# A change to a kernel

A Trainium2 kernel in raw Bass. Each change is traced through the code before it is run; then its result is given, and at the end why.

## The inputs

The reference program's inputs, by name, type and shape:

~~~text
x: float32 [2, 512, 128]
cond_1024: float32 [2, 128]
mask_BxS_bk0: bool [2, 512]
L0_cond_wi: float32 [128, 128]
L0_cond_ni: float32 [128]
L0_cond_wf: float32 [128, 128]
L0_cond_nf: float32 [128]
L0_cond_wg: float32 [128, 128]
L0_cond_ng: float32 [128]
L0_cond_wo: float32 [128, 128]
L0_cond_no_: float32 [128]
L0_cond_gn: float32 [128]
L0_cond_wm1: float32 [1024, 128]
L0_cond_nm1: float32 [128]
L0_cond_wm2: float32 [128, 512]
L0_cond_nm2: float32 [512]
L0_cond_wa0: float32 [128, 128]
L0_cond_na0: float32 [128]
L0_cond_wa1: float32 [1152, 128]
L0_cond_na1: float32 [128]
L0_cond_wa2: float32 [128, 576]
L0_cond_na2: float32 [576]
L0_cond_wa3: float32 [768, 128]
L0_cond_ba3: float32 [768]
L0_cond_na3: float32 [128]
L0_cond_wr: float32 [768]
L0_cond_wa4: float32 [768, 768]
L0_cond_ba4: float32 [768]
L0_cond_na4: float32 [768]
L1_cond_w_qkv: float32 [128, 384]
L1_cond_w_proj: float32 [128, 128]
L1_cond_b_proj: float32 [128]
L1_cond_w_fc1: float32 [128, 512]
L1_cond_b_fc1: float32 [512]
L1_cond_w_fc2: float32 [512, 128]
L1_cond_b_fc2: float32 [128]
L1_cond_w_ada: float32 [128, 768]
L1_cond_b_ada: float32 [768]
L2_cond_ada_w: float32 [128, 384]
L2_cond_ada_b: float32 [384]
L2_cond_ssm_w1: float32 [128, 128]
L2_cond_ssm_b1: float32 [128]
L2_cond_ssm_w2: float32 [128, 128]
L2_cond_ssm_b2: float32 [128]
L2_cond_bwd_w1: float32 [128, 128]
L2_cond_bwd_b1: float32 [128]
L2_cond_bwd_w2: float32 [128, 128]
L2_cond_bwd_b2: float32 [128]
L2_cond_ffada_w: float32 [128, 384]
L2_cond_ffada_b: float32 [384]
L2_cond_ff_w1: float32 [128, 256]
L2_cond_ff_b1: float32 [256]
L2_cond_ff_w2: float32 [256, 128]
L2_cond_ff_b2: float32 [128]
L3_cond_Wqkv: float32 [128, 384]
L3_cond_Wproj: float32 [128, 128]
L3_cond_bproj: float32 [128]
L3_cond_W1: float32 [128, 512]
L3_cond_b1: float32 [512]
L3_cond_W2: float32 [512, 128]
L3_cond_b2: float32 [128]
L3_cond_g1: float32 [128]
L3_cond_be1: float32 [128]
L3_cond_g2: float32 [128]
L3_cond_be2: float32 [128]
L3_cond_Wada: float32 [128, 768]
L3_cond_bada: float32 [768]
~~~

## The kernel

This version passes the check below. Parts that the changes do not touch are left out, as marked.

~~~python
# ... lines 1 to 7 stand in the diff
B, S, D = 2, 512, 128
TB = S // 128
NH, HD = 16, D // 16
HG = 4
ADA = 576
ADC = 5
OUT6 = 6 * D
MAGIC = 12582912.0
SCALE = float(HD) ** -0.5
NEG = -1.0e30
NP = NH // 2
# ... lines 19 to 21 left out
ZERO_PLACE, MAX_PLACE = 3, 7
MPARTS = 4
WA_N = (D, 2 * ADA, ADC * D, OUT6, 6 * OUT6)
WA_AT = (0, D, D + 2 * ADA, D + 2 * ADA + ADC * D, D + 2 * ADA + ADC * D + OUT6)
# ... lines 26 to 31 stand in the diff
ROWA_N = 4032
ATT_W = {"ada": 0, "qkv": 768, "proj": 1152, "fc1": 1280, "fc2": 1792}
ATT_WN = 2304
L2_W = {"ada": 0, "w1": 768, "w2": 1024, "f1": 1280, "f2": 1536}
L2_WN = 1792
COL = {"ada1": 0, "ada2": 4, "ada3": 8, "b1_1": 12, "b1_2a": 16, "b1_2f": 18, "b1_3": 20, "g1": 24, "be1": 25, "g2": 26, "be2": 27, "c": 28}
COL_N = 30
ROWG_N = 13 * D
def build(nc, x_in, out, wa_in, w0_in, w1_in, w2_in, w3_in, row0_in, rowa_in, rowg_in, col_in, mask_in, c_in, ident_in,
          cmask_in, inv_in, sel_in, fill_in):
    with ExitStack() as ctx:
        def sb(name, shape, dt=F32):
            return ctx.enter_context(nc.sbuf_tensor(name, shape, dt))
        sems = {}
        def sem(name):
            if name not in sems:
                sems[name] = ctx.enter_context(nc.semaphore(name))
            return sems[name]
        x_tok = sb("x_tok", [128, B * TB, D])
        xn = sb("xn", [128, B * TB, D])
# ... lines 52 to 55 left out
        def stack_of(a, qk, b, h, lo, hi):
            row = 64 * (h % 2)
            return stacks[row:row + 64, a, qk, b, h // 2, lo:hi]
        wf32 = big[:, :].bitcast(F32)
        NWA, NW0 = sum(WA_N), sum(W0_N)
        wa_f = wf32[:, 0:NWA]
        w0_f = wf32[:, NWA:NWA + NW0]
        at = NWA + NW0
        rowa = wf32[0:2, at:at + ROWA_N]
        cv, cq, csg = [wf32[0:2, at + ROWA_N + k * OUT6:at + ROWA_N + (k + 1) * OUT6] for k in range(3)]
# ... lines 66 to 71 stand in the diff
        row0 = sb("row0", [128, ROW0_N])
        rowg = sb("rowg", [128, ROWG_N])
        col = sb("col", [128, COL_N])
        maskb = sb("maskb", [128, B * TB], U8)
        maskf = sb("maskf", [128, B * TB])
        ident = sb("ident", [128, 128])
# ... lines 78 to 80 left out
        ones = sb("ones", [128, 128])
        half = sb("half", [128, 8])
        magic = sb("magic", [128, 2])
# ... lines 84 to 87 left out
        PS += [E[0][:, 0, :], E[0][:, 1, :], E[1][:, 0, :], E[1][:, 1, :]]
        PS += [ctx.enter_context(nc.psum_tensor(f"ps{i}", [128, 512], F32)) for i in range(6, 8)]
        bank = [p[:, :] for p in PS]
        st6 = sb("st6", [128, 8, 6])
# ... lines 92 to 98 stand in the diff
        cs = hT[0:2].rearrange("p b t -> p (b t)")[:, 0:OUT6]
        cst = sb("cst", [2, 8])
        cqT = sb("cqT", [128, 12], BF16)
        pbc = sb("pbc", [128, B, OUT6])
        mx = scr[:, 0:1024].rearrange("p (t d) -> p t d", d=D)
        vq = [scr[:, 1024 * (1 + m):1024 * (2 + m)].rearrange("p (t d) -> p t d", d=D) for m in range(3)]
        sg = [scr[:, 1024 * (4 + m):1024 * (5 + m)].rearrange("p (t d) -> p t d", d=D) for m in range(3)]
# ... lines 106 to 110 left out
        hu = scr[:, 1024:1024 + 4096].rearrange("p (t d) -> p t d", d=512)
        hv = scr[:, 5120:5120 + 4096].rearrange("p (t d) -> p t d", d=512)
# ... lines 113 to 115 left out
        modc = sb("modc", [128, 3, 4, B])
# ... lines 117 to 135 left out
        oT = scr[:, 8192:9216].rearrange("p (k t) -> p k t", k=2)
        rec = sb("rec", [128, 2, TB, HG])
        o_tok = xn[:, :, :].rearrange("p t (h e) -> p t h e", h=NH)
# ... lines 139 to 142 left out
            def link(ins):
                count[0] += 1
                ins.then_inc(sem(name), 1)
                eng.wait_ge(sem(name), count[0])
# ... lines 147 to 149 left out
        def bt(b):
            return slice(TB * b, TB * b + TB)
        def wide(ap, n=TB):
            return ap.rearrange("p (o k) -> p o k", o=1).broadcast_to([ap.shape[0], n, ap.shape[1]])
        def per_token(ap, k=D):
# ... lines 155 to 163 stand in the diff
                3: dict(w=w2, at=L2_W["f1"], n=2, bias=COL["b1_2f"], func=ACT.Gelu_apprx_tanh),
                5: dict(w=w3, at=ATT_W["fc1"], n=4, bias=COL["b1_3"], func=ACT.Gelu)}
        SEQ = ((0, "att", 1), (1, "mlp", 1), (2, "mlp", 2), (3, "mlp", 3), (4, "att", 3), (5, "mlp", 5))
# ... lines 167 to 179 left out
        EARLY = {52: "o_turn", 54: "proj", 60: "n_turn"}
        COPIED, MODULATED, NORMED = 54, 62, 57
        TURNS = [(n, b) for n, _, _ in SEQ for b in range(B) if b or n not in (1, 5)]
# ... lines 183 to 188 stand in the diff
            maxima = [("max", u, i) for u in range(8) for i in range(n)]
            at, slots = 0, [[]]
            def advance(to):
                nonlocal at
                while at < min(to, len(maxima)):
# ... lines 194 to 217 left out
        def _(sp):
            def load(dst, src, name):
                sp.dma_start(dst, src).then_inc(sem(name), 16)
# ... lines 221 to 233 stand in the diff
            load(rowg[:], rowg_in.broadcast_to([128, ROWG_N]), "ld_w123")
            load(w2[:], w2_in, "ld_w123")
            load(w3[:], w3_in, "ld_w123")
            load(maskb[:], mask_in, "ld_w123")
            sp.wait_ge(sem("tern"), len(PARTS))
            sp.wait_ge(sem("params_rows"), 2)
            zeros, ones_row = fill_in[0:1, :], fill_in[1:2, :]
            load(big[ZERO_PLACE::8, :], zeros.broadcast_to([16, 2 * NH * B * S]), "filled")
            load(big[MAX_PLACE + 8::16, :], zeros.broadcast_to([8, 2 * NH * B * S]), "filled")
            load(big[MAX_PLACE::16, :], ones_row.broadcast_to([8, 2 * NH * B * S]), "filled")
            for a, (layer, causal) in enumerate(((1, False), (3, True))):
                for b in range(B):
                    for part, made in enumerate(("hi", "mid", "split")):
                        for qk, pieces in enumerate((PIECES, PIECES_K)):
                            sp.wait_ge(sem(f"a{a}_{made}"), 2 * b + qk + 1)
                            for j in [j for j, piece in enumerate(pieces) if piece == part]:
                                sp.dma_start(stacks[PLACE[j]::8, a, qk, b], spl[:, qk, part, b, :]).then_inc(
# ... lines 251 to 256 left out
            pieces = [(b, i0, i1) for b in range(B) for _, i0, i1 in VALUE_BANKS[5, b]]
            for k, (b, i0, i1) in enumerate(pieces):
                sp.wait_ge(sem("x_done"), k + 1)
                sp.dma_start(out[b, i0 * 128:i1 * 128].rearrange("(t p) d -> p t d", p=128),
                             x_tok[:, TB * b + i0:TB * b + i1]).then_inc(sem("stored"), 16)
            sp.wait_ge(sem("stored"), 16 * len(pieces))
        @block.gpsimd
        def _(pool):
            link = chained(pool, "pool_chain")
            def inv_root(dst, src, wait, count, done, n):
                pool.wait_ge(sem(wait), count)
                nc.gpsimd.tensor_tensor(dst, src, half[0:src.shape[0], 0:n], ALU.pow).then_inc(sem(done), 1)
# ... lines 269 to 279 stand in the diff
                root("ms_a", b)
            GATED = ((w1, ATT_W["proj"], 1, 0, 0), (w1, ATT_W["fc2"], 4, 0, 1), (w2, L2_W["w2"], 2, 1, 0),
                     (w2, L2_W["f2"], 2, 1, 1), (w3, ATT_W["proj"], 1, 2, 0), (w3, ATT_W["fc2"], 4, 2, 1))
            def gated_weights(n):
# ... lines 284 to 287 left out
                if n == 2:
                    link(nc.gpsimd.tensor_tensor(rowg[:, 8 * D:9 * D], rowg[:, 8 * D:9 * D], rowg[:, 12 * D:13 * D], ALU.add))
                src = w[:, at:at + k * D].rearrange("p (c d) -> p c d", c=k)
                for b in (1, 0):
                    dst = wg1[:, WG1_AT[n]:WG1_AT[n] + k * D].rearrange("p (c d) -> p c d", c=k) if b else src
                    link(nc.gpsimd.tensor_tensor(dst, src, wide(gbc[:, layer, b, which], k), ALU.mult))
# ... lines 294 to 326 left out
            def add_bias(n, b):
                pool.wait_ge(sem("n_xn"), B * n + b + 1)
                nc.gpsimd.tensor_tensor(x_tok[:, bt(b)], x_tok[:, bt(b)], wide(gate_bias(n, b)),
                                        ALU.add).then_inc(sem("n_bias"), 1)
            def n_root(n, b):
                inv_root(rstd[:, bt(b)], var[:, bt(b)], "n_var", B * n + b + 1, "n_root", TB)
            for n, kind, layer in SEQ:
# ... lines 334 to 344 left out
                if kind == "att":
                    a = 0 if layer == 1 else 1
                    n_max = len(max_steps(layer == 3))
                    def max_parts(u):
                        m = nm[:, u % 2].rearrange("p (k r) -> p k r", k=2)
                        pool.wait_ge(sem(f"a{a}_max"), n_max * (u + 1))
                        part = [nm3[:, u % 2, :, i] for i in range(3)]
# ... lines 352 to 355 left out
                        nc.gpsimd.tensor_tensor(part[2], left, part[1],
                                                ALU.subtract).then_inc(sem(f"a{a}_nm3"), 1)
# ... lines 358 to 364 left out
                    if layer == 1:
                        for qk in range(2):
                            pool.wait_ge(sem(f"a{a}_mid"), 2 + qk + 1)
                            nc.gpsimd.tensor_tensor(spl[:, qk, 2, 1], resid[:, qk], spl[:, qk, 1, 1],
                                                    ALU.subtract).then_inc(sem(f"a{a}_split"), 1)
# ... lines 370 to 392 left out
        def _(dve):
            v = nc.vector
            link = chained(dve, "dve_chain")
            def ternary(j, w, at, n, to):
                for lo in range(0, n, 1152):
                    m = min(1152, n - lo)
                    src, dst = w[:, at + lo:at + lo + m], tern[:, to + lo:to + lo + m]
                    v.tensor_scalar(dst, src, wsc[:, j:j + 1], 0.5, ALU.mult, ALU.is_gt)
                    link(v.tensor_scalar(below[:, 0:m], src, wsc[:, j:j + 1], -0.5, ALU.mult, ALU.is_lt))
                    link(v.tensor_tensor(dst, dst, below[:, 0:m], ALU.subtract))
# ... lines 403 to 438 stand in the diff
            def half_stats(ts):
                for t in ts:
                    last = v.bn_stats(st6[:, t], x_tok[:, t])
                link(last)
                for t in ts:
                    last = v.bn_aggr(mv[:, t], st6[:, t])
                return last
            def norm_stats(b, eps, done, stats=True):
                if stats:
                    link(half_stats(tiles(b)))
                v.tensor_scalar(var[:, bt(b)], mv[:, bt(b), 1], eps, None, ALU.add).then_inc(sem(done), 1)
            def normed(b, wait, count):
                dve.wait_ge(sem(wait), count)
                for t in tiles(b):
                    last = v.tensor_scalar(xn[:, t], x_tok[:, t], mv[:, t, 0:1], rstd[:, t:t + 1],
                                           ALU.subtract, ALU.mult)
                return last
# ... lines 456 to 458 left out
            step = [0]
            def stats_rows(src, n, eps, fill, k):
                fill.pop(0)()
                dve.wait_ge(sem("c_ss"), k)
# ... lines 463 to 472 stand in the diff
                link(v.tensor_scalar(cst[:, 4:5], cst[:, 3:4], cst[:, 2:3], 1e-5, ALU.mult, ALU.max))
# ... lines 474 to 479 stand in the diff
                full = n // 128
                dve.wait_ge(sem("c_qT"), p)
                last = v.tensor_scalar(cqT[:, 0:2 * full], bank[0][:, 0:2 * full], MAGIC, None, ALU.subtract)
                if nch > full:
                    last = v.tensor_scalar(cqT[0:64, 2 * full:2 * nch], bank[0][0:64, 2 * full:2 * nch], MAGIC, None,
                                           ALU.subtract)
# ... lines 486 to 493 stand in the diff
                def f():
                    if b == 0:
# ... lines 496 to 540 stand in the diff
            link(last)
# ... lines 542 to 554 stand in the diff
                v.tensor_tensor(mx[:, bt(b)], mx[:, bt(b)], wide(rows[:, at:at + D]), ALU.add).then_inc(sem(done), 1)
            def mean_square(b, wait, src, n, eps, done):
                dve.wait_ge(sem(wait), b + 1)
                v.tensor_scalar(var[:, bt(b)], src, 1.0 / n, eps, ALU.mult, ALU.add).then_inc(sem(done), 1)
            def factors(b, m, j, r, done):
                s = bt(b)
                if isinstance(m, slice):
                    k = m.stop - m.start
                    r = r.rearrange("p (o t) -> p o t", o=1).broadcast_to([128, k, TB])
                    q127 = m127[:, j].rearrange("p (k o) -> p k o", o=1).broadcast_to([128, k, TB])
# ... lines 565 to 569 left out
                else:
                    v.tensor_scalar(q4[:, 4, m, s], q4[:, 1, m, s], m127[:, j:j + 1], None, ALU.mult)
                v.scalar_tensor_tensor(q4[:, 3, m, s], q4[:, 2, m, s], 127.0, r, ALU.mult, ALU.mult).then_inc(sem(done), 1)
            def amax(b, m, src):
                return v.tensor_reduce(q4[:, 0, m, bt(b)], src, AX.X, ALU.max, apply_absolute_value=True)
            def ints(b, m, wait, count, bk, done):
                dve.wait_ge(sem(wait), count)
                v.tensor_scalar(qT[:, m, b], bank[bk], MAGIC, None, ALU.subtract).then_inc(sem(done), 1)
# ... lines 578 to 600 left out
            def scan_input(b):
                dve.wait_ge(sem("sig_a"), b + 1)
                link(v.tensor_tensor(vq[0][:, bt(b)], vq[0][:, bt(b)], sg[0][:, bt(b)], ALU.mult))
                v.tensor_tensor(vq[0][:, bt(b)], vq[0][:, bt(b)], sg[1][:, bt(b)], ALU.mult).then_inc(sem("iv"), 1)
            def scan(b):
                dve.wait_ge(sem("fT"), b + 1)
                v.tensor_tensor_scan(oT[:, b], hT[:, b], bank[4 * b], 0.0, ALU.mult, ALU.add).then_inc(sem("scan"), 1)
            def gated_scan(b):
                dve.wait_ge(sem("o_tok"), b + 1)
                dve.wait_ge(sem("gg"), b + 1)
                v.tensor_tensor(vq[0][:, bt(b)], bank3(4 * b + 3), vq[2][:, bt(b)], ALU.mult).then_inc(sem("u_a"), 1)
# ... lines 612 to 615 left out
            def u_mean_square(b):
# ... lines 617 to 622 left out
                v.tensor_scalar(var[:, s], ssq[:, 2, s], 1.0 / D, 1e-8, ALU.mult, ALU.add).then_inc(sem("ms_u"), 1)
# ... lines 624 to 646 left out
            def h_mean_square(b):
# ... lines 648 to 652 left out
                v.tensor_scalar(var[:, s], ssq[:, 3, s], 1.0 / 512, 1e-8, ALU.mult, ALU.add).then_inc(sem("ms_h"), 1)
# ... lines 654 to 658 left out
            def h_ints(t):
# ... lines 660 to 662 left out
                v.tensor_scalar(hqT[:, t % 2], bank[t % 2], MAGIC, None, ALU.subtract).then_inc(sem("hqT"), 1)
# ... lines 664 to 670 left out
            def n_normed(n, b, centred=True):
                if not centred:
                    normed(b, "n_root", B * n + b + 1).then_inc(sem("n_xn"), 1)
# ... lines 674 to 678 left out
                v.tensor_tensor(xn[:, bt(b)], xn[:, bt(b)], per_token(rstd[:, bt(b)]), ALU.mult).then_inc(sem("n_xn"), 1)
            def less_high(a, b, qk):
# ... lines 681 to 684 left out
                v.tensor_tensor(resid[:, qk], bank[QK_BANKS[k]], spl[:, qk, 0, b], ALU.subtract).then_inc(sem(f"a{a}_r"), 1)
            def low(a, b, qk):
                dve.wait_ge(sem(f"a{a}_mid"), 2 * b + qk + 1)
                v.tensor_tensor(spl[:, qk, 2, b], resid[:, qk], spl[:, qk, 1, b], ALU.subtract).then_inc(sem(f"a{a}_split"), 1)
# ... lines 689 to 777 left out
            for n, kind, layer in SEQ:
                if kind == "att":
# ... lines 780 to 785 left out
                    for item, u, *step_ in (x for slot in schedule(len(steps)) for x in slot):
# ... lines 787 to 800 left out
                        src = bank[RING[ring % len(RING)]]
# ... lines 802 to 817 left out
                        elif item == "parts":
                            if u >= 2:
                                dve.wait_ge(sem(f"a{a}_mrow{u % 2}"), 16 * (u // 2))
                            v.tensor_copy(nmp[:, u % 2], src.bitcast(BF16)[0:64, 0:128]).then_inc(sem(f"a{a}_nmp"), 1)
                        elif item == "proj":
                            dve.wait_ge(sem("n_bias"), bias_no(n, u))
                            v.tensor_tensor(x_tok[:, bt(u)], x_tok[:, bt(u)], src.rearrange("p (t d) -> p t d", d=D),
                                            ALU.add).then_inc(sem(f"a{a}_x"), 1)
                            dve.wait_ge(sem(f"a{a}_x"), u + 1)
                            norm_stats(u, NORMS[n + 1][2], "n_var")
                        else:
                            b, g = u // 4, u % 4
                            src = src.rearrange("p (t h r) -> p t h r", t=TB, h=HG)
# ... lines 831 to 834 left out
                else:
                    for b in range(B):
                        if n != 2:
                            dve.wait_ge(sem("n_bias"), bias_no(n, b))
                        for bk, i0, i1 in VALUE_BANKS[n, b]:
# ... lines 840 to 850 left out
                            if n == 5:
                                dve.sem_inc(sem("x_done"), 1)
                            else:
                                last = half_stats(range(TB * b + i0, TB * b + i1))
# ... lines 855 to 858 left out
        def _(act):
            s_ = nc.scalar
# ... lines 861 to 863 left out
            s_.activation(cs[:, 0:D], crow[:], ACT.Silu).then_inc(sem("silu_c"), 1)
            s_.activation(cT[:], col[:, COL["c"]:COL["c"] + 2], ACT.Silu).then_inc(sem("silu_c"), 1)
            def squares(count, n):
                act.wait_ge(sem("c_src"), count)
                s_.activation(junk[0:2, 0:n] if n <= 512 else jrow[:, 0:n], cs[:, 0:n], ACT.Square,
                              accum_out=cst[:, 0:1]).then_inc(sem("c_ss"), 1)
                act.wait_ge(sem("c_ss"), count)
            jrow = pbc[0:2, 0, :]
            def magnitudes(j, src, to, n):
# ... lines 873 to 918 stand in the diff
                act.wait_ge(sem(wait), b + 1)
                for i, t in enumerate(tiles(b)):
                    last = s_.activation(junk[:, i * D:(i + 1) * D], src(b, i, t), ACT.Square, accum_out=ssq[:, k, t:t + 1])
                last.then_inc(sem(done), 1)
                act.wait_ge(sem(done), b + 1)
            def quantise(b, wait, count, src, m, dst, done):
                act.wait_ge(sem(wait), count)
                for t in tiles(b):
                    last = s_.activation(dst[:, t], src[:, t], ACT.Identity, bias=magic[:, 0:1], scale=q4[:, 3, m, t:t + 1])
                last.then_inc(sem(done), 1)
            def turned_ints(b, wait, bk, done):
                act.wait_ge(sem(wait), b + 1)
                s_.activation(qT[:, 0, b], bank[bk], ACT.Identity, bias=magic[:, 1:2]).then_inc(sem(done), 1)
            for b in range(B):
                row_squares(b, "mx_a", lambda b, i, t: mx[:, t], 0, "ss_a")
            for b in range(B):
                act.wait_ge(sem("pbc_rest"), b + 1)
                s_.copy(pbc[:, b, 2 * D:], bank[4 * b]).then_inc(sem("pbc_copied"), 1)
            table(ACT.Sigmoid)
            def gates_a(b):
# ... lines 939 to 941 left out
                s_.activation(sg[1][:, s], vq[1][:, s], ACT.Sigmoid, scale=-1.0).then_inc(sem("sig_a"), 1)
                s_.activation(mx[:, s], vq[1][:, s], ACT.Sigmoid).then_inc(sem("f"), 1)
                s_.activation(sg[2][:, s], vq[2][:, s], ACT.Sigmoid).then_inc(sem("sig_g"), 1)
            def scan_copy(b):
                act.wait_ge(sem("ifT"), b + 1)
                s_.copy(hT[:, b], bank[4 * b + 1]).then_inc(sem("fT"), 1)
# ... lines 948 to 952 left out
            def gate(t):
                act.wait_ge(sem("h_ps"), t + 1)
                s_.activation(hv[:, t], bank[2 + 2 * (t % 2)], ACT.Silu, scale=q4[:, 4, 0, t:t + 1]).then_inc(sem("h_sig"), 1)
            def hidden_squares(t):
# ... lines 957 to 959 left out
                s_.activation(junk[:, 0:512], hu[:, t], ACT.Square, accum_out=ssq[:, 3, t:t + 1]).then_inc(sem("ss_h"), 1)
            def quantised_hidden(t):
                act.wait_ge(sem("fac_h"), t // TB + 1)
                s_.activation(hv[:, t], hv[:, t], ACT.Identity, bias=magic[:, 0:1],
                              scale=q4[:, 3, 1, t:t + 1]).then_inc(sem("qm_h"), 1)
# ... lines 965 to 1011 left out
            def modulate(n, b, src, name, count):
                l, k, _ = NORMS[n]
# ... lines 1014 to 1016 left out
                s_.activation(hT[:, b], src, ACT.Identity, bias=modc[:, l - 1, k, b:b + 1],
                              scale=modc[:, l - 1, k + 1, b:b + 1]).then_inc(sem("n_hT"), 1)
            for n, kind, layer in SEQ:
                if kind == "att":
                    a, causal = (0, False) if layer == 1 else (1, True)
                    for b in range(B):
                        modulate(n, b, bank[TURN_BANK], "n_T", TURNS.index((n, b)) + 1)
                        for qk in range(2):
                            i = 2 * b + qk
                            act.wait_ge(sem(f"a{a}_qk"), i + 1)
                            s_.copy(spl[:, qk, 0, b], bank[QK_BANKS[i]]).then_inc(sem(f"a{a}_hi"), 1)
                        for qk in range(2):
                            i = 2 * b + qk
                            act.wait_ge(sem(f"a{a}_r"), i + 1)
                            s_.copy(spl[:, qk, 1, b], resid[:, qk]).then_inc(sem(f"a{a}_mid"), 1)
# ... lines 1032 to 1035 left out
                    def parts_out(u):
# ... lines 1037 to 1040 left out
                        s_.copy(nmp[:, u % 2], bank[RING[r % len(RING)]].bitcast(BF16)[0:64, 0:128]).then_inc(
                            sem(f"a{a}_nmp"), 1)
                    def unit_out(u):
# ... lines 1044 to 1046 left out
                        s_.copy(oT[:, u % 2], bank[6]).then_inc(sem(f"a{a}_pvs"), 1)
                    def turned_output(b):
                        r = ring_place(len(max_steps(causal)), ("o_turn", b))
                        act.wait_ge(sem(f"a{a}_ring"), r + 1)
                        s_.copy(hT[:, b], bank[RING[r % len(RING)]]).then_inc(sem(f"a{a}_oTs"), 1)
# ... lines 1052 to 1061 left out
                    for u in range(8):
                        for kt in range(TB):
                            q0 = 128 * kt if causal else 0
                            for p in range(2):
# ... lines 1066 to 1076 left out
                                s_.activation(P[:, kt % 2, 2 * p:2 * p + 2, q0:S], E[(e - 1) % 2][:, :, q0:S], ACT.Exp,
                                              scale=SCALE).then_inc(sem(f"a{a}_p"), 1)
# ... lines 1079 to 1083 left out
                else:
                    m = MLPS[n]
                    for b in range(B):
                        if (n, b) in TURNS:
                            modulate(n, b, bank[b], "n_T", TURNS.index((n, b)) + 1)
                        for c in range(m["n"]):
                            i = m["n"] * b + c
                            act.wait_ge(sem(f"n{n}_h"), i + 1)
                            s_.activation(hid[:, b, c], bank[2 + i % 4], m["func"],
                                          bias=col[:, m["bias"] + c:m["bias"] + c + 1]).then_inc(sem(f"n{n}_hid"), 1)
                    if n + 1 in MLPS and MLPS[n + 1]["func"] != m["func"]:
                        table(MLPS[n + 1]["func"])
        @block.tensor
        def _(pe):
# ... lines 1098 to 1112 stand in the diff
                    for c in range(nch):
                        r = min(128, n - 128 * c)
                        at = WA_AT[wj] + c * width + lo
                        last = t_.matmul(bank[bk][0:2, 0:m], cqT[0:r, 2 * c:2 * c + 2], tern[0:r, at:at + m],
                                         start=(c == 0), stop=(c == nch - 1))
                last.then_inc(sem("c_y"), 1)
            def keep_warm(bk, n, with_tern=True):
# ... lines 1120 to 1133 stand in the diff
                for k, part in enumerate((0, 1, 3, 4)):
                    t_.matmul(bank[6][:, 8 * l + 2 * k:8 * l + 2 * k + 2], w[:, part * D:(part + 1) * D], cT[:],
                              start=True, stop=True)
                for b in range(B):
                    for k, part in enumerate((2, 5)):
# ... lines 1139 to 1146 stand in the diff
                t_.matmul(bank[4 * b + 2][:, 0:2 * D], sel[:, b], cs[:, 0:2 * D], start=True, stop=True).then_inc(sem("pbc"), 1)
            for b in range(B):
                t_.matmul(bank[4 * b], sel[:, b], cs[:, 2 * D:OUT6], start=True, stop=True).then_inc(sem("pbc_rest"), 1)
            def turn(bk, src, b, done=None):
                for i, t in enumerate(tiles(b)):
                    last = t_.transpose(bank[bk][:, i * D:(i + 1) * D], src[:, t], ident[:])
                if done:
                    last.then_inc(sem(done), 1)
            def product(bk, m, b, j):
                at = NWA + W0_AT[j - 5]
                for i in range(TB):
# ... lines 1158 to 1164 stand in the diff
                    pe.wait_ge(sem("pbc_copied"), b + 1)
                pe.wait_ge(sem("qm_a"), 3 * b + m + 1)
                if m == 2:
# ... lines 1168 to 1173 stand in the diff
                product(4 * b + 2, 2, b, WG).then_inc(sem("y_a"), 1)
            def turn_if(b):
                pe.wait_ge(sem("iv"), b + 1)
# ... lines 1177 to 1179 left out
            def turn_scan(b):
                pe.wait_ge(sem("scan"), b + 1)
                for i in range(TB):
                    last = t_.transpose(bank[4 * b + 3][:, i * D:(i + 1) * D], oT[:, b, i * D:(i + 1) * D], ident[:])
# ... lines 1184 to 1319 left out
            for n, kind, layer in SEQ:
                if kind == "att":
# ... lines 1322 to 1339 left out
                    def consumed(r):
# ... lines 1341 to 1344 left out
                        pe.wait_ge(sem(f"a{a}_{name}"), kinds[:r + 1].count(kinds[r]))
# ... lines 1346 to 1491 left out
def kernel(**inputs):
# ... lines 1493 to 1532 left out
    arrays = {
# ... lines 1534 to 1538 left out
        "fill": np.stack([np.zeros(2 * NH * B * S), np.tile(np.repeat([0.0, 1.0], NP * B * S), 2)]).astype(ml_dtypes.bfloat16),
# ... lines 1540 to 1549 left out
~~~

## The check

Each version is built for the chip and then run in the instruction-level simulator with its race detector on. The run must end, and the outputs must be finite and agree with the reference within bounds. A version can fail by a data race, a semaphore race, a deadlock, NaN or inf, wrong values, a read of memory that it has not written, or a refusal by the build. The simulator fills memory that was never written with NaN and refuses most reads of bytes that still belong to an earlier tile.

## Change 1, to the kernel above

~~~diff
--- before.py
+++ after.py
@@ -1,7 +1,7 @@
 import concourse.bass as bass
 from concourse import mybir
 from contextlib import ExitStack
-F32, BF16, U8 = mybir.dt.float32, mybir.dt.bfloat16, mybir.dt.uint8
+F32, BF16, U8, I16 = mybir.dt.float32, mybir.dt.bfloat16, mybir.dt.uint8, mybir.dt.int16
 ACT = mybir.ActivationFunctionType
 ALU = mybir.AluOpType
 AX = mybir.AxisListType
@@ -26,6 +26,7 @@
 W0_N = (D, D, D, D, 8 * D, 4 * D)
 W0_AT = (0, D, 2 * D, 3 * D, 4 * D, 12 * D)
 WI, WF, WG, WO, WM1, WM2 = range(5, 11)
+WA4_PART = 6 * OUT6 // 3
 ROW0 = {"ni": 0, "nf": 128, "ng": 256, "no": 384, "gn": 512, "nm1": 640, "nm2": 768}
 ROW0_N = 1280
 ROWA = {"na0": 0, "na1": 128, "na2": 256, "na3": 832, "ba3": 960, "wr": 1728, "ba4": 2496, "na4": 3264}
@@ -66,6 +67,8 @@
         tern = sb("tern", [128, NWA + NW0], BF16)
         scr = sb("scr", [128, 9216], F32)
         below = scr[:, 0:OUT6 * 3].bitcast(BF16)
+        wa_int = scr[:, 2304:5888].bitcast(I16)
+        w0_int = scr[:, 8192:9216].bitcast(I16)
         w1 = sb("w1", [128, ATT_WN])
         w2 = sb("w2", [128, L2_WN])
         w3 = sb("w3", [128, ATT_WN])
@@ -92,7 +95,7 @@
         mv = sb("mv", [128, 8, 2])
         rstd = sb("rstd", [128, 8])
         var = sb("var", [128, 8])
-        absum = sb("absum", [128, 12])
+        absum = sb("absum", [128, 13])
         mean = sb("mean", [128, 11])
         wsc = sb("wsc", [128, 11])
         m127 = sb("m127", [128, 11])
@@ -155,9 +158,14 @@
             return ap.rearrange("p (t o) -> p t o", o=1).broadcast_to([128, ap.shape[1], k])
         def bank3(i):
             return bank[i].rearrange("p (t d) -> p t d", d=D)
-        PARTS = ([(4, wa_f, WA_AT[4] + i * 1152, 1152, WA_AT[4] + i * 1152) for i in range(4)]
+        PARTS = ([(j, wa_f, WA_AT[j], WA_N[j], WA_AT[j]) for j in (1, 2, 3)]
+                 + [(4, wa_f, WA_AT[4] + i * 1152, 1152, WA_AT[4] + i * 1152) for i in range(4)]
                  + [(5 + j, w0_f, W0_AT[j], W0_N[j], NWA + W0_AT[j]) for j in range(6)])
         LAYERS = {1: (w1, ATT_W), 2: (w2, L2_W), 3: (w3, ATT_W)}
+        def part_ints(i):
+            _, w, at, n, _ = PARTS[i]
+            ints, lo = (w0_int, at) if w is w0_f else (wa_int, at - WA_AT[1])
+            return ints[:, lo:lo + n]
         NORMS = [(1, 0, 1e-5), (1, 2, 1e-5), (2, 0, 1e-6), (2, 2, 1e-6), (3, 0, 1e-5), (3, 2, 1e-5)]
         MLPS = {1: dict(w=w1, at=ATT_W["fc1"], n=4, bias=COL["b1_1"], func=ACT.Gelu),
                 2: dict(w=w2, at=L2_W["w1"], n=2, bias=COL["b1_2a"], func=ACT.Gelu),
@@ -183,6 +191,7 @@
         VALUE_BANKS = {(n, b): ((6 + b, 0, TB // 2), (b, TB // 2, TB)) if b or n in (2, 3) else ((6 + b, 0, TB),)
                        for n in MLPS for b in range(B)}
         START_FILL = (8, 4)
+        TOTAL_BANK = {1: 7, 2: 6, 3: 7, 4: 7}
         TURN_BANK, QK_BANKS, V_BANKS = 4, (2, 3, 6, 2), (5, 3)
         RING = (0, 1, 7)
         def schedule(n):
@@ -221,13 +230,15 @@
             load(crow[:], c_in, "ld_cond")
             load(rowa, rowa_in, "ld_cond")
             load(col[:], col_in, "ld_col")
+            load(wa_f[:, 0:WA_AT[2]], wa_in[:, 0:WA_AT[2]], "ld_wa")
             load(inv[:], inv_in, "ld_const")
+            load(ident[:], ident_in, "ld_const")
+            load(wa_f[:, WA_AT[2]:WA_AT[4]], wa_in[:, WA_AT[2]:WA_AT[4]], "ld_wa23")
             load(sel[:], sel_in, "ld_const")
-            load(ident[:], ident_in, "ld_const")
             load(cmask[:], cmask_in, "ld_const")
-            load(wa_f[:, 0:WA_AT[4]], wa_in[:, 0:WA_AT[4]], "ld_wa")
+            load(wa_f[:, WA_AT[4]:WA_AT[4] + WA4_PART], wa_in[:, WA_AT[4]:WA_AT[4] + WA4_PART], "ld_wa4")
             load(x_tok[:], x_in.rearrange("b (t p) d -> p (b t) d", p=128), "ld_x")
-            load(wa_f[:, WA_AT[4]:NWA], wa_in[:, WA_AT[4]:NWA], "ld_wa4")
+            load(wa_f[:, WA_AT[4] + WA4_PART:NWA], wa_in[:, WA_AT[4] + WA4_PART:NWA], "ld_wa4_rest")
             load(w0_f, w0_in, "ld_w0")
             load(row0[:], row0_in.broadcast_to([128, ROW0_N]), "ld_row0")
             load(w1[:], w1_in, "ld_w123")
@@ -269,11 +280,20 @@
             link(nc.gpsimd.memset(half[:], -0.5))
             link(nc.gpsimd.memset(nm3[:], 0.0))
             nc.gpsimd.memset(ones[:], 1.0).then_inc(sem("ones"), 1)
+            def normed_x(b):
+                pool.wait_ge(sem("ln_a_root"), 2 * b + 1)
+                link(nc.gpsimd.tensor_tensor(xn[:, bt(b)], x_tok[:, bt(b)], per_token(mv[:, bt(b), 0]), ALU.subtract))
+                nc.gpsimd.tensor_tensor(xn[:, bt(b)], xn[:, bt(b)], per_token(rstd[:, bt(b)]),
+                                        ALU.mult).then_inc(sem("ln_a_root"), 1)
             for k in range(6):
                 inv_root(cst[:, 2:3], cst[:, 1:2], "c_ms", k + 1, "c_root", 1)
-                if k in (2, 4):
-                    b = k // 2 - 1
-                    inv_root(rstd[:, bt(b)], var[:, bt(b)], "ln_a", b + 1, "ln_a_root", TB)
+                if k == 1:
+                    inv_root(rstd[:, bt(0)], var[:, bt(0)], "ln_a", 1, "ln_a_root", TB)
+                    normed_x(0)
+                if k == 4:
+                    inv_root(rstd[:, bt(1)], var[:, bt(1)], "ln_a", 2, "ln_a_root", TB)
+                if k == 5:
+                    normed_x(1)
             def root(stage, b):
                 inv_root(rstd[:, bt(b)], var[:, bt(b)], stage, b + 1, stage + "_root", TB)
             for b in range(B):
@@ -403,36 +423,38 @@
             def weight_scales(k, j0, j1):
                 dve.wait_ge(sem("wtotal"), k)
                 s = slice(j0, j1)
-                link(v.tensor_copy(mean[:, s], bank[7][:, s]))
-                if k == 2:
-                    link(v.tensor_tensor(mean[:, 4:5], mean[:, 4:5], bank[7][:, 11:12], ALU.add))
+                sums = bank[TOTAL_BANK[k]]
+                link(v.tensor_copy(mean[:, s], sums[:, s]))
+                if j0 == 4:
+                    for j in (11, 12):
+                        link(v.tensor_tensor(mean[:, 4:5], mean[:, 4:5], sums[:, j:j + 1], ALU.add))
                 link(v.tensor_tensor(mean[:, s], mean[:, s], inv[:, s], ALU.mult))
                 link(v.tensor_scalar(mean[:, s], mean[:, s], 1e-5, None, ALU.max))
-                v.tensor_scalar(m127[:, s], mean[:, s], 1.0 / 127.0, None, ALU.mult)
                 link(v.reciprocal(wsc[:, s], mean[:, s]))
+                v.tensor_scalar(m127[:, s], mean[:, s], 1.0 / 127.0, None, ALU.mult).then_inc(sem("wscales"), 1)
             v.memset(magic[:, 0:1], MAGIC).then_inc(sem("ones"), 1)
             v.memset(magic[:, 1:2], -MAGIC).then_inc(sem("ones"), 1)
-            dve.wait_ge(sem("ld_const"), 64)
-            weight_scales(1, 0, 4)
-            ternary(0, wa_f, WA_AT[0], WA_N[0], WA_AT[0])
             dve.wait_ge(sem("silu_c"), 2)
+            dve.sem_inc(sem("c_src"), 1)
             for b in range(B):
                 last = v.tensor_copy(cbc[:, b], cT[:, b:b + 1].broadcast_to([128, 128]))
             link(last)
             dve.sem_inc(sem("params_rows"), 1)
-            def modulation(l):
+            def modulation_columns():
                 dve.wait_ge(sem("mods"), 1)
-                link(v.tensor_tensor(modc[:, l], bank[6][:, 8 * l:8 * l + 8].rearrange("p (k b) -> p k b", b=B),
-                                     col[:, 4 * l:4 * l + 4].rearrange("p (k o) -> p k o", o=1).broadcast_to([128, 4, B]),
-                                     ALU.add))
-                v.tensor_scalar(modc[:, l, 1], modc[:, l, 1], 1.0, None, ALU.add)
-                link(v.tensor_scalar(modc[:, l, 3], modc[:, l, 3], 1.0, None, ALU.add))
-                if l == 2:
-                    for k in range(2):
-                        sh, sc_ = modc[:, l, 2 * k], modc[:, l, 2 * k + 1]
-                        link(v.scalar_tensor_tensor(sh, sc_, col[:, COL["be1"] + 2 * k:COL["be1"] + 2 * k + 1], sh,
-                                                    ALU.mult, ALU.add))
-                        link(v.tensor_scalar(sc_, sc_, col[:, COL["g1"] + 2 * k:COL["g1"] + 2 * k + 1], None, ALU.mult))
+                flat = modc[:].rearrange("p l k b -> p (l k) b")
+                link(v.tensor_tensor(flat, bank[6][:, 0:24].rearrange("p (k b) -> p k b", b=B),
+                                     col[:, 0:12].rearrange("p (k o) -> p k o", o=1).broadcast_to([128, 12, B]), ALU.add))
+                link(v.tensor_scalar(flat[:, 1::2], flat[:, 1::2], 1.0, None, ALU.add))
+                for k in range(2):
+                    sh, sc_ = modc[:, 2, 2 * k], modc[:, 2, 2 * k + 1]
+                    v.scalar_tensor_tensor(sh, sc_, col[:, COL["be1"] + 2 * k:COL["be1"] + 2 * k + 1], sh,
+                                           ALU.mult, ALU.add)
+                for k in range(2):
+                    sc_ = modc[:, 2, 2 * k + 1]
+                    last = v.tensor_scalar(sc_, sc_, col[:, COL["g1"] + 2 * k:COL["g1"] + 2 * k + 1], None, ALU.mult)
+                link(last)
+            def modulation_gates(l):
                 v.tensor_tensor(gbc[:, l].rearrange("p b k d -> p b (k d)"),
                                 bank[(1, 4, 5)[l]].rearrange("p (b k) -> p b k", b=B),
                                 wide(rowg[:, 2 * D * l:2 * D * (l + 1)], B), ALU.add).then_inc(sem("gates"), 1)
@@ -463,10 +485,10 @@
                 v.tensor_scalar(cst[:, 1:2], cst[:, 0:1], 1.0 / n, eps, ALU.mult, ALU.add).then_inc(sem("c_ms"), 1)
                 fill.pop(0)()
                 dve.wait_ge(sem("c_root"), k)
-            def bit_rows(src, n, name, j, fill):
+            def quantised_row(src, n, name, fill):
                 k = step[0] = step[0] + 1
-                p = k - (k == 6)
-                dve.sem_inc(sem("c_src"), 1)
+                if k > 1:
+                    dve.sem_inc(sem("c_src"), 1)
                 link(v.tensor_tensor(cv[:, 0:n], src, row(name, n), ALU.mult))
                 link(v.tensor_reduce(cst[:, 3:4], cv[:, 0:n], AX.X, ALU.max, apply_absolute_value=True))
                 stats_rows(src, n, 1e-8, fill, k)
@@ -474,6 +496,8 @@
                 link(v.reciprocal(cst[:, 5:6], cst[:, 4:5]))
                 link(v.tensor_scalar(cst[:, 5:6], cst[:, 5:6], cst[:, 2:3], 127.0, ALU.mult, ALU.mult))
                 v.tensor_scalar(cq[:, 0:n], cv[:, 0:n], cst[:, 5:6], MAGIC, ALU.mult, ALU.add).then_inc(sem("c_q"), 1)
+            def row_product(n, j, fill):
+                p = step[0] - (step[0] == 6)
                 link(v.tensor_scalar(cst[:, 6:7], cst[:, 4:5], m127[0:2, j:j + 1], None, ALU.mult))
                 fill.pop(0)()
                 nch = (n + 127) // 128
@@ -486,8 +510,6 @@
                 last.then_inc(sem("c_qTs"), 1)
                 fill.pop(0)()
                 dve.wait_ge(sem("c_y"), p)
-            def tern_wa(j, lo=0, n=None):
-                return lambda: ternary(j, wa_f, WA_AT[j] + lo, n or WA_N[j], WA_AT[j] + lo)
             def nothing():
                 pass
             def stats_x(b):
@@ -496,45 +518,49 @@
                         dve.wait_ge(sem("ld_x"), 16)
                     norm_stats(b, 1e-6, "ln_a")
                 return f
-            def normed_x(b):
-                return lambda: link(normed(b, "ln_a_root", b + 1))
+            def scales(*a):
+                return lambda: weight_scales(*a)
             def clip(i0, i1):
                 def f():
                     for i in range(i0, i1):
-                        _, w, at, n, _ = PARTS[i]
+                        _, _, _, n, to = PARTS[i]
                         dve.wait_ge(sem("rounded"), i + 1)
-                        v.tensor_scalar(w[:, at:at + n], w[:, at:at + n], MAGIC + 1.0, MAGIC - 1.0, ALU.min,
-                                        ALU.max).then_inc(sem("clipped"), 1)
+                        v.tensor_scalar(tern[:, to:to + n], part_ints(i), 1.0, -1.0, ALU.min, ALU.max).then_inc(sem("tern"), 1)
                 return f
-            def main_scales():
-                dve.wait_ge(sem("ld_w0"), 16)
-                weight_scales(2, 4, 11)
-                dve.sem_inc(sem("wscales"), 1)
-            bit_rows(cs[:, 0:D], D, "na0", 0, [tern_wa(1, 0, 576), tern_wa(1, 576, 576), nothing, nothing])
+            quantised_row(cs[:, 0:D], D, "na0", [nothing, nothing])
+            dve.wait_ge(sem("ld_const"), 64)
+            weight_scales(1, 0, 2)
+            ternary(0, wa_f, WA_AT[0], WA_N[0], WA_AT[0])
+            row_product(D, 0, [nothing, scales(2, 2, 4)])
             link(v.tensor_scalar(cs[:, 0:D], bank[2][0:2, 0:D], cst[:, 6:7], None, ALU.mult))
-            bit_rows(cs[:, 0:D], D, "na1", 1, [nothing, tern_wa(2), nothing, tern_wa(3)])
+            quantised_row(cs[:, 0:D], D, "na1", [nothing, clip(0, 1)])
+            row_product(D, 1, [nothing, stats_x(0)])
             for lo, hi, gbank in ((0, 512, 2), (512, ADA, 4)):
                 last = v.tensor_scalar(cs[:, lo:hi], bank[gbank][0:2, 0:hi - lo], cst[:, 6:7], None, ALU.mult)
             link(last)
             dve.sem_inc(sem("c_gate"), 1)
+            clip(1, 3)()
             dve.wait_ge(sem("c_sig"), 1)
             for lo, hi, ybank in ((0, 512, 3), (512, ADA, 5)):
                 last = v.scalar_tensor_tensor(cs[:, lo:hi], bank[ybank][0:2, 0:hi - lo], cst[:, 6:7], csg[:, lo:hi],
                                               ALU.mult, ALU.mult)
             link(last)
-            bit_rows(cs[:, 0:ADA], ADA, "na2", 2, [nothing, main_scales, nothing, lambda: (clip(0, 1)(), stats_x(0)())])
+            quantised_row(cs[:, 0:ADA], ADA, "na2", [nothing, scales(3, 4, 5)])
+            row_product(ADA, 2, [nothing, nothing])
             link(v.tensor_scalar(cs[:, 0:D], bank[2][0:2, 0:D], cst[:, 6:7], None, ALU.mult))
-            bit_rows(cs[:, 0:D], D, "na3", 3, [nothing, clip(1, 2), nothing, lambda: (clip(2, 3)(), normed_x(0)())])
+            quantised_row(cs[:, 0:D], D, "na3", [nothing, clip(3, 4)])
+            row_product(D, 3, [nothing, clip(4, 5)])
             for lo, hi, ybank in ((0, 512, 2), (512, OUT6, 3)):
                 last = v.scalar_tensor_tensor(cs[:, lo:hi], bank[ybank][0:2, 0:hi - lo], cst[:, 6:7],
                                               row("ba3", OUT6)[:, lo:hi], ALU.mult, ALU.add)
             link(last)
             dve.sem_inc(sem("c_src"), 1)
             step[0] += 1
-            stats_rows(cs, OUT6, 1e-6, [clip(3, 4), stats_x(1)], step[0])
+            stats_rows(cs, OUT6, 1e-6, [stats_x(1), scales(4, 5, 11)], step[0])
             link(v.scalar_tensor_tensor(cs, cs, cst[:, 2:3], row("wr", OUT6), ALU.mult, ALU.mult))
-            bit_rows(cs, OUT6, "na4", 4, [lambda: modulation(0), normed_x(1), nothing,
-                                          lambda: (modulation(1), clip(4, 8)(), modulation(2))])
+            quantised_row(cs, OUT6, "na4", [nothing, clip(5, 6)])
+            row_product(OUT6, 4, [clip(6, 7), lambda: (modulation_columns(), [modulation_gates(l) for l in range(3)],
+                                                       clip(7, 12)())])
             for lo, hi, ybank in ((0, 512, 2), (512, OUT6, 3)):
                 last = v.scalar_tensor_tensor(cs[:, lo:hi], bank[ybank][0:2, 0:hi - lo], cst[:, 6:7],
                                               row("ba4", OUT6)[:, lo:hi], ALU.mult, ALU.add)
@@ -542,13 +568,14 @@
             v.tensor_scalar(cs[:, D:2 * D], cs[:, D:2 * D], 1.0, None, ALU.add)
             link(v.tensor_scalar(cs[:, 4 * D:5 * D], cs[:, 4 * D:5 * D], 1.0, None, ALU.add))
             dve.sem_inc(sem("params_rows"), 1)
-            clip(8, 10)()
+            clip(12, 13)()
             v.tensor_copy(maskf[:], maskb[:])
             def modulated(b, wait, at, done):
                 if wait:
                     link(normed(b, wait, b + 1))
                     rows = pbc[:, b]
                 else:
+                    dve.wait_ge(sem("ln_a_root"), 2 * (b + 1))
                     dve.wait_ge(sem("pbc"), b + 1)
                     rows = bank[4 * b + 2]
                 link(v.tensor_tensor(mx[:, bt(b)], xn[:, bt(b)], wide(rows[:, at + D:at + 2 * D]), ALU.mult))
@@ -873,46 +900,53 @@
                 return s_.activation(tern[:, to:to + n], src[:, 0:n], ACT.Abs, accum_out=absum[:, j:j + 1])
             def rounded(i):
                 j, w, at, n, _ = PARTS[i]
-                src = w[:, at:at + n]
-                s_.activation(src, src, ACT.Identity, bias=magic[:, 0:1], scale=wsc[:, j:j + 1]).then_inc(sem("rounded"), 1)
-            def ternaries(i0, i1):
-                for i in range(i0, i1):
-                    _, w, at, n, to = PARTS[i]
-                    act.wait_ge(sem("clipped"), i + 1)
-                    s_.activation(tern[:, to:to + n], w[:, at:at + n], ACT.Identity,
-                                  bias=magic[:, 1:2]).then_inc(sem("tern"), 1)
+                s_.activation(part_ints(i), w[:, at:at + n], ACT.Identity, scale=wsc[:, j:j + 1]).then_inc(sem("rounded"), 1)
+            def wa4_magnitudes(i):
+                return magnitudes((4, 11, 12)[i], wa_f[:, WA_AT[4] + i * WA4_PART:], WA_AT[4] + i * WA4_PART, WA4_PART)
+            def w0_magnitudes(j):
+                return magnitudes(5 + j, w0_f[:, W0_AT[j]:], NWA + W0_AT[j], W0_N[j])
+            squares(1, D)
             act.wait_ge(sem("ld_wa"), 16)
-            for j in range(4):
+            for j in range(2):
                 last = magnitudes(j, wa_f[:, WA_AT[j]:], WA_AT[j], WA_N[j])
             last.then_inc(sem("absum"), 1)
-            squares(1, D)
+            act.wait_ge(sem("ld_wa23"), 16)
+            for j in range(2, 4):
+                last = magnitudes(j, wa_f[:, WA_AT[j]:], WA_AT[j], WA_N[j])
+            last.then_inc(sem("absum"), 1)
+            act.wait_ge(sem("ones"), 3)
+            act.wait_ge(sem("wscales"), 1)
+            rounded(0)
             squares(2, D)
+            act.wait_ge(sem("wscales"), 2)
+            rounded(1)
+            rounded(2)
             act.wait_ge(sem("ld_wa4"), 16)
-            part = WA_N[4] // 2
-            for i, j in enumerate((4, 11)):
-                magnitudes(j, wa_f[:, WA_AT[4] + i * part:], WA_AT[4] + i * part, part)
+            wa4_magnitudes(0)
+            act.wait_ge(sem("ld_wa4_rest"), 16)
+            wa4_magnitudes(1)
             act.wait_ge(sem("c_gate"), 1)
             s_.activation(csg[:, 0:ADA], cs[:, 0:ADA], ACT.Silu).then_inc(sem("c_sig"), 1)
+            wa4_magnitudes(2).then_inc(sem("absum"), 1)
+            squares(3, ADA)
             act.wait_ge(sem("ld_w0"), 16)
-            for j in range(6):
-                last = magnitudes(5 + j, w0_f[:, W0_AT[j]:], NWA + W0_AT[j], W0_N[j])
-            last.then_inc(sem("absum"), 1)
-            squares(3, ADA)
-            act.wait_ge(sem("ones"), 3)
-            act.wait_ge(sem("wscales"), 1)
-            for i in range(3):
+            for j in range(4):
+                w0_magnitudes(j)
+            act.wait_ge(sem("wscales"), 3)
+            rounded(3)
+            w0_magnitudes(4)
+            squares(4, D)
+            rounded(4)
+            rounded(5)
+            w0_magnitudes(5).then_inc(sem("absum"), 1)
+            rounded(6)
+            squares(5, OUT6)
+            act.wait_ge(sem("wscales"), 4)
+            rounded(7)
+            rounded(8)
+            squares(6, OUT6)
+            for i in range(9, len(PARTS)):
                 rounded(i)
-            squares(4, D)
-            rounded(3)
-            ternaries(0, 2)
-            squares(5, OUT6)
-            ternaries(2, 4)
-            squares(6, OUT6)
-            for i in range(4, len(PARTS)):
-                rounded(i)
-            ternaries(4, len(PARTS))
-            act.wait_ge(sem("ones"), 3)
-            act.wait_ge(sem("ones"), 3)
             def table(func):
                 s_.activation(warm[:], ones[:, 0:1], func)
             def row_squares(b, wait, src, k, done):
@@ -1098,15 +1132,17 @@
             t_ = nc.tensor
             pe.wait_ge(sem("ld_const"), 64)
             pe.wait_ge(sem("ones"), 3)
-            pe.wait_ge(sem("absum"), 1)
-            t_.matmul(bank[7][:, 0:4], ones[:], absum[:, 0:4], start=True, stop=True).then_inc(sem("wtotal"), 1)
-            def rows_product(k, n, wj, outs):
-                nch = (n + 127) // 128
+            def total(k, j0, j1):
+                pe.wait_ge(sem("absum"), k)
+                t_.matmul(bank[TOTAL_BANK[k]][:, j0:j1], ones[:], absum[:, j0:j1], start=True, stop=True).then_inc(sem("wtotal"), 1)
+            def turned_row(k, n):
                 pe.wait_ge(sem("c_q"), k)
-                for c in range(nch):
+                for c in range((n + 127) // 128):
                     m = min(128, n - 128 * c)
                     last = t_.transpose(bank[0][0:m, 2 * c:2 * c + 2], cq[:, 128 * c:128 * c + m], ident[0:2, 0:2])
                 last.then_inc(sem("c_qT"), 1)
+            def rows_product(k, n, wj, outs):
+                nch = (n + 127) // 128
                 pe.wait_ge(sem("c_qTs"), k)
                 width = WA_N[wj] // nch if wj != 2 else D
                 for bk, lo, m in outs:
@@ -1120,14 +1156,23 @@
                 moving = tern[:, 0:512] if with_tern else cmask[:, 0:4].rearrange("p k t -> p (k t)")
                 for _ in range(n):
                     t_.matmul(bank[bk], cmask[:, 0], moving, start=True, stop=True)
+            turned_row(1, D)
+            total(1, 0, 2)
+            total(2, 2, 4)
             rows_product(1, D, 0, [(2, 0, D)])
+            turned_row(2, D)
+            pe.wait_ge(sem("tern"), 1)
             rows_product(2, D, 1, [(2, 0, 512), (4, 512, 64), (3, ADA, 512), (5, ADA + 512, 64)])
-            pe.wait_ge(sem("absum"), 2)
-            t_.matmul(bank[7][:, 4:12], ones[:], absum[:, 4:12], start=True, stop=True).then_inc(sem("wtotal"), 1)
-            keep_warm(1, 7, False)
+            total(3, 4, 13)
+            keep_warm(1, 5, False)
+            turned_row(3, ADA)
+            pe.wait_ge(sem("tern"), 2)
             rows_product(3, ADA, 2, [(2, 0, D)])
-            keep_warm(1, 7, False)
+            keep_warm(1, 5, False)
+            turned_row(4, D)
+            pe.wait_ge(sem("tern"), 3)
             rows_product(4, D, 3, [(2, 0, 512), (3, 512, 256)])
+            total(4, 5, 11)
             pe.wait_ge(sem("ld_w123"), 16 * 5)
             pe.wait_ge(sem("params_rows"), 1)
             for l, w in enumerate((w1, w2, w3)):
@@ -1139,8 +1184,8 @@
                         last = t_.matmul(bank[(1, 4, 5)[l]][:, (2 * b + k) * D:(2 * b + k + 1) * D], cbc[:, b],
                                          w[:, part * D:(part + 1) * D], start=True, stop=True)
             last.then_inc(sem("mods"), 1)
-            keep_warm(7, 16, False)
-            pe.wait_ge(sem("tern"), 4)
+            turned_row(5, OUT6)
+            pe.wait_ge(sem("tern"), 7)
             rows_product(5, OUT6, 4, [(2, 0, 512), (3, 512, 256)])
             pe.wait_ge(sem("params_rows"), 2)
             for b in range(B):
@@ -1158,7 +1203,6 @@
                     last = t_.matmul(bank[bk][:, i * D:(i + 1) * D], qT[:, m, b, i * D:(i + 1) * D], tern[:, at:at + D],
                                      start=True, stop=True)
                 return last
-            pe.wait_ge(sem("tern"), len(PARTS))
             keep_warm(1, 18)
             def turn_a(b, m):
                 if m == 0:
@@ -1168,6 +1212,8 @@
                     pe.wait_ge(sem("qT_a"), 3 * b + 1)
                 turn(4 * b + (0, 2, 0)[m], vq[m], b, "qm_aT")
             def products_a(b):
+                if b == 0:
+                    pe.wait_ge(sem("tern"), len(PARTS))
                 pe.wait_ge(sem("qT_a"), 3 * b + 3)
                 product(4 * b + 1, 0, b, WI)
                 product(4 * b + 3, 1, b, WF)
~~~

### Trace

1. The diff in order.
- I16 is added. `WA4_PART` = 6*768//3 = 1536.
- `wa_int` and `w0_int` are int16 views of `scr`. `absum` grows from 12 to 13 columns.
- PARTS gains three leading entries (13 in all), with `part_ints`. `TOTAL_BANK = {1: 7, 2: 6, 3: 7, 4: 7}`.
- Loads: `ld_wa` is split into `ld_wa`, `ld_wa23`, `ld_wa4` and `ld_wa4_rest`; `ident` moves up.
- Pool: `normed_x` moves here, with new counts of `ln_a_root`.
- DVE: `weight_scales` takes its bank from `TOTAL_BANK`, adds columns 11 and 12, and increments `wscales`. Modulation is split in two. `bit_rows` becomes `quantised_row` and `row_product`. `clip` writes `tern` itself.
- ACT: a new order of magnitudes, squares and rounding; `ternaries` and "clipped" go.
- PE: `total`, `turned_row`, and waits on `tern` at 1, 2, 3, 7 and 13.

2. Sizes of the int views. WA_N is 128, 1152, 640, 768, 4608, so NWA = 7296. `wa_int` spans 3584 words, or 7168 int16, and the last part ends at 7296-128 = 7168. `w0_int` has 2048 int16 and W0 sums to 16*128 = 2048. `below` is `scr[:, 0:2304]`, which ends where `wa_int` begins. These fit.

3. `ld_const`: inv, ident, sel and cmask make four loads, 64. Each split weight load has its own semaphore, and the ACT read behind it waits for 16. The loads 0:1280, 1280:2688, 2688:4224 and 4224:7296 cover the three 1536-wide parts of layer 4. Part 0 needs only `ld_wa4`; parts 1 and 2 follow `ld_wa4_rest`.

4. Row counters. `c_src` gets one after `silu_c`, then one for each k > 1: 2, 3, 4, the explicit one for the fifth, then 6. ACT squares 1 to 6 match. `c_q` reaches 5, and `row_product` uses p = step - (step == 6), giving 1, 2, 3, 4, 5. Each fill list has two entries and each function pops two.

5. Can the pool loop block? At k = 1 it gives `c_root` 2, then waits for `ln_a` 1, which `stats_x(0)` in the second `row_product` gives; DVE needed only `c_root` 2 to get there. At k = 4 it gives `c_root` 5 and waits for `ln_a` 2, from `stats_x(1)`, popped before that row's `c_ss` wait. `ln_a_root` runs 1, 2, 3, 4; `normed_x` waits at 1 and 3, and DVE waits at 2 and 4. No cycle forms.

6. ACT against DVE. `wscales` is 1 for columns 0:2, 2 for 2:4, 3 for column 4, 4 for 5:11. `rounded(0)` waits for 1, `rounded(1..2)` for 2, `rounded(3..6)` for 3, `rounded(7..)` for 4. `clip(0, 1)` needs `rounded` 1, which ACT issues before `squares(2)`; `clip(3, 4)` needs 4, issued before `squares(4)`; `clip(7, 12)` follows `squares(6)`. Each Abs pass into `tern` precedes the rounding of the same part on ACT, whose queue the Trainium skill's PSUM page calls strict FIFO, and `clip` waits on `rounded`. That closes the overwrite of `tern`.

7. `wtotal` and `absum`. ACT increments `absum` after columns 0:2, after 2:4, after `wa4_magnitudes(2)` (columns 4, 11, 12), and after `w0_magnitudes(5)` (columns 5 to 10). On PE the calls are `total(1, 0, 2)`, `total(2, 2, 4)`, `total(3, 4, 13)` and `total(4, 5, 11)`. The first, second and fourth read columns that their counts cover.

8. Does `total(3, 4, 13)` read only written columns? It runs `t_.matmul(bank[TOTAL_BANK[k]][:, j0:j1], ones[:], absum[:, j0:j1], ...)` once `absum` is 3, so its moving operand is `absum[:, 4:13]`, nine columns. Only 4, 11 and 12 are written at that count. Columns 5 to 10 are outputs of `w0_magnitudes`, since `magnitudes(5 + j, ...)` has `accum_out=absum[:, j:j + 1]` with its own first argument. No printed memset touches `absum`.

9. The order in time. PE needs `c_qTs` 2 and `tern` 1 before the second row product, whose `c_y` 2 leads to DVE's `c_gate`. ACT passes `c_gate`, does the Silu and then `wa4_magnitudes(2)`, so PE is normally already standing at `total(3)`. The matmul then starts at once. ACT must still wait for `c_src` 3, do `squares(3, ADA)`, see `c_ss` 3 and `ld_w0`, and only then write column 5. The read therefore meets six columns of never-written SBUF, which hold NaN.

10. Would the NaN spread? `weight_scales(3, 4, 5)` copies column 4 and adds 11 and 12, so it uses finite sums. `total(4, 5, 11)` overwrites bank 7 columns 5 to 10 with `start=True`. Final outputs would be clean, but the read itself is of bytes that nothing has written.

11. Is the later write ordered behind that read? `w0_magnitudes(0)` to `(3)` come before `act.wait_ge(sem("wscales"), 3)`. `squares(3)` waits on `c_src` 3, which DVE raises before it waits on `wtotal` 3. No wait ties ACT to the PE read, so columns 5 to 8 also race. This second fault has the same cause and is met at the ACT write, after the matmul.

12. PSUM neighbours, briefly. `total(2)` writes bank 6 while DVE may read bank 7. `total(3)` comes after `c_qTs` 2, past DVE's read of bank 7. `total(4)` follows `c_qTs` 4, past `scales(3, 4, 5)`. The `mods` writes to bank 6 come behind `params_rows` and later counts. These are ordered.

13. Forecast. The counters and int views hold, but `total(3, 4, 13)` spans six columns filled only by a later stage. The unwritten read should come first, on the matmul; the unordered ACT writes to the same columns are the second fault and could be what is reported instead.

Verdict before the run: it reads memory that it has not written, or goes out of bounds (chance of passing: 7 in 100).

### Result

The version read memory that it had not written, or went out of bounds.

~~~text
RuntimeError: Attempt to read data for sbuf tensor absum (id: 33) accessed memory that's partially uninitialized
~~~

## Trying a fix

Step 8 found it: the message's absum, sbuf tensor id 33, is the moving operand of total(3, 4, 13). At absum count 3 only columns 4, 11 and 12 of 4:13 are written. The total must name just those, which also removes step 11's race.

~~~diff
--- before.py
+++ after.py
@@ -1133,7 +1133,9 @@
             pe.wait_ge(sem("ld_const"), 64)
             pe.wait_ge(sem("ones"), 3)
-            def total(k, j0, j1):
+            def total(k, *spans):
                 pe.wait_ge(sem("absum"), k)
-                t_.matmul(bank[TOTAL_BANK[k]][:, j0:j1], ones[:], absum[:, j0:j1], start=True, stop=True).then_inc(sem("wtotal"), 1)
+                for j0, j1 in spans:
+                    last = t_.matmul(bank[TOTAL_BANK[k]][:, j0:j1], ones[:], absum[:, j0:j1], start=True, stop=True)
+                last.then_inc(sem("wtotal"), 1)
             def turned_row(k, n):
                 pe.wait_ge(sem("c_q"), k)
@@ -1158,11 +1160,11 @@
                     t_.matmul(bank[bk], cmask[:, 0], moving, start=True, stop=True)
             turned_row(1, D)
-            total(1, 0, 2)
-            total(2, 2, 4)
+            total(1, (0, 2))
+            total(2, (2, 4))
             rows_product(1, D, 0, [(2, 0, D)])
             turned_row(2, D)
             pe.wait_ge(sem("tern"), 1)
             rows_product(2, D, 1, [(2, 0, 512), (4, 512, 64), (3, ADA, 512), (5, ADA + 512, 64)])
-            total(3, 4, 13)
+            total(3, (4, 5), (11, 13))
             keep_warm(1, 5, False)
             turned_row(3, ADA)
@@ -1173,5 +1175,5 @@
             pe.wait_ge(sem("tern"), 3)
             rows_product(4, D, 3, [(2, 0, 512), (3, 512, 256)])
-            total(4, 5, 11)
+            total(4, (5, 11))
             pe.wait_ge(sem("ld_w123"), 16 * 5)
             pe.wait_ge(sem("params_rows"), 1)
~~~

Stage 3 now reads columns 4, 11 and 12 only, all written before absum reaches 3, so ACT may fill 5 to 10 freely. The two matmuls write disjoint columns of bank 7, and start clears bits but leaves the first result. wtotal still rises once per stage, on the last matmul. The new risk is the one-column matmul; a race elsewhere in the reordered row chain, hidden by the early stop, weighs more. Chance of passing: 77 in 100.

The patched version passed the check.

The run confirms that the wider slice was the fault and that no race or deadlock lay behind it in the simulator; the patched version was not run on a chip. The patch cures the fault with no wait added. It keeps the split totals and gives up only the single matmul of stage 3. Another place to mend is the column layout: with the three sums of layer 4 in adjacent columns, one slice would do.

## Why change 1 failed

The rule that decides the case is the check's: no read of bytes that nothing has written. Before the change, the second total waited for a count that ACT raised after both halves of layer 4 and all six sums over `w0_f`, which `w0_magnitudes` now makes, so its slice 4:12 was full. The change moved those six behind a later count and left them inside the slice.

On a chip the stray sums would land in `bank[7][:, 5:11]`, which `weight_scales(3, 4, 5)` does not read and `total(4, 5, 11)` overwrites before `weight_scales(4, 5, 11)` reads them. By the code, only the checker objects (not run).

The trace in hindsight. Steps 8 and 9 decided it, and they hold. Recounted, one clause is false and decided nothing: step 1 has `ld_wa` split four ways, but `ld_wa4` was there before, and `ld_wa` and `ld_wa4` are each split in two. The ranges in step 3 are right. The result settles the doubt in step 13 over whether the unordered writes might be reported instead: the unwritten read came first. Step 8's "No printed memset touches `absum`" leaned on the printed lines alone, and the message bears it out. The second fault, in step 11, was shown by no run. The patched version does not have it: its count-3 matmuls leave columns 5 to 10 alone, and the fourth total waits for `absum` 4, after all six `w0_magnitudes`.

To carry over. When one reduction over a buffer of partial sums is split into stages behind a counter, list for each count the columns already written and compare them with the whole slice read. A slice `j0:j1` spanning two needed columns also reads every column between them.
